# A change to a kernel

A Trainium2 kernel in raw Bass. Each change is traced through the code before it is run; then its result is given, and at the end why.

## The inputs

From the reference program:

~~~python
kernel_name = 'mk_macaron_d1_jaxref_r8_83ef56'
~~~

The reference program's inputs, by name, type and shape:

~~~text
L0_attn_x: float32 [8, 512, 128]
L0_attn_wq: float32 [128, 128]
L0_attn_bq: float32 [128]
L0_attn_wk: float32 [128, 128]
L0_attn_bk: float32 [128]
L0_attn_wv: float32 [128, 128]
L0_attn_bv: float32 [128]
L0_attn_wo: float32 [128, 128]
L0_attn_bo: float32 [128]
L0_attn_gamma: float32 [128]
L0_attn_beta: float32 [128]
L0_ffn_router_w: float32 [64, 128]
L0_ffn_w_gate: float32 [64, 128, 96]
L0_ffn_w_up: float32 [64, 128, 96]
L0_ffn_w_down: float32 [64, 96, 128]
L0_ffn_ws_gate_up: float32 [128, 192]
L0_ffn_ws_down: float32 [96, 128]
~~~

## The kernel

This version passes the check below. Parts that the changes do not touch are left out, as marked.

~~~python
from contextlib import ExitStack
import concourse.bass as bass
from concourse import mybir
F32 = mybir.dt.float32
BF16 = mybir.dt.bfloat16
U32 = mybir.dt.uint32
I32 = mybir.dt.int32
ALU = mybir.AluOpType
ACT = mybir.ActivationFunctionType
X = mybir.AxisListType.X
P = 128
def macaron_kernel(nc, x_in, wq, bq, wk, bk, wv, bv, wo, bo, gamma, beta,
                   router_w, w_gate, w_up, w_down, ws_gate_up, ws_down, out):
    B, S, D = x_in.shape
    T = B * S
    NT = T // P
    E, _, F = w_gate.shape
    K8, C = 8, 64
    NP2 = E // 2
    GT = 4
    NG = NT // GT
    NQ = E // 4
    XW = D + E
# ... lines 24 to 28 left out
    MR = P - 2
    BT = 4
    NB = T // BT
# ... lines 32 to 34 left out
    NPB = 8
    AW = 19072
    assert NH * HS == P and C * 2 == P and T % (P * GT) == 0
    x_rows = x_in.rearrange("b s d -> (b s) d")
    out_rows = out.rearrange("b s d -> (b s) d")
    xw_dram = [nc.dram_tensor(f"dispatch_rows{p}", [T, XW], F32, kind="Internal").ap() for p in range(2)]
    parts_dram = nc.dram_tensor("qk_parts", [4, NH, 2 * NPART, P, HS], BF16, kind="Internal").ap()
    ctx_dram = nc.dram_tensor("ctx", [4, P, 512], F32, kind="Internal").ap()
    acc_dram = [nc.dram_tensor(f"sums{p}", [T + 2 * P, D], F32, kind="Internal").ap() for p in range(2)]
    list_dram = [nc.dram_tensor(f"lists{p}", [E, C], F32, kind="Internal").ap() for p in range(2)]
    with ExitStack() as ctx:
# ... lines 46 to 49 left out
        def wait(eng, s, value):
            if isinstance(s, Event):
                s, value = s.sem, value + s.base
            if isinstance(value, int) and value <= 0:
                return
            eng.wait_ge(s, value)
# ... lines 56 to 74 left out
        x_sb = sb("x_sb", [P, NT, D])
        z_sb = sb("z_sb", [P, NT * D])
        xT_all = z_sb[:]
        wg_sb = sb("wg_sb", [P, E, F])
        wu_sb = sb("wu_sb", [P, E, F])
        wd_sb = sb("wd_sb", [F, E, D])
        wsgu_sb = sb("wsgu_sb", [P, 2 * F])
        wsd_sb = sb("wsd_sb", [F, D])
        rw_sb = sb("rw_sb", [E, D])
        rwT = sb("rwT", [P, E])
        ident = sb("ident", [P, P])
        identb = sb("identb", [P, P], BF16)
        weight_of = sb("weight_of", [P, P // BT], BF16)
# ... lines 88 to 91 left out
        sidx = sb("sidx", [P, NP2], U32)
        sums_sb = sb("sums_sb", [P, 4 * D])
        sum_r = [sums_sb[:, i * 2 * D:(i + 1) * 2 * D] for i in range(2)]
# ... lines 95 to 98 left out
        xn_sb = sb("xn_sb", [P, 2, GT, D])
# ... lines 100 to 108 left out
        xT_r = [carve(GT * P) for _ in range(2)]
        d_r = [carve(GT * E) for _ in range(2)]
        e_r = [carve(GT * E) for _ in range(2)]
        top_r = [carve(GT * K8) for _ in range(2)]
        w_r = [carve(GT * E) for _ in range(2)]
        m_r = [carve(GT) for _ in range(2)]
        den_r = [carve(GT) for _ in range(2)]
        lists = carve(2 * NT * E)
        key = lists[:, 0:NT * E // 2].bitcast(BF16)
        KT = lists[:, NT * E:NT * E + NB // 2]
        candidates = lists[0:E, NT * E // 2:NT * E // 2 + BT * C]
        small = lists[0:E, NT * E + NB // 2:NT * E + NB // 2 + (3 + BT) * C]
        block_top = small[:, 0:C]
        block_bits, block_key = [small[:, i * C:(i + 1) * C].bitcast(I32) for i in (1, 2)]
        block_bit = [small[:, (3 + b) * C:(4 + b) * C].bitcast(I32) for b in range(BT)]
        cand = carve(C)
        merged = carve(2 * C)
        slots = carve(C)
        kc = carve(NP2)
        tokf = carve(NP2)
        gidx = carve(NP2).bitcast(U32)
        NGB = 16
        gat = [carve(XW) for _ in range(NGB)]
        gT = [carve(2 * P) for _ in range(2)]
        sil = [carve(4 * C) for _ in range(2)]
        hid = [carve(4 * C) for _ in range(2)]
        y_r = [carve(2 * D) for _ in range(2)]
# ... lines 136 to 144 left out
        shs = [xT_r[0], xT_r[1]]
# ... lines 146 to 159 left out
        def heads(stack, rows, g):
            return stack[rows, g * 512:(g + 1) * 512]
        wqk_raw = sb("wqk_raw", [P, 2 * D])
        wqk_sb = sb("wqk_sb", [P, 2 * D])
        wv_sb = sb("wv_sb", [P, D])
        wo_sb = sb("wo_sb", [P, D])
        bqk_sb = sb("bqk_sb", [P, 2])
        bv_sb = sb("bv_sb", [P, 32])
        bo_sb = sb("bo_sb", [P, D])
        gamma_sb = sb("gamma_sb", [P, D])
        beta_sb = sb("beta_sb", [P, D])
        statz = sb("statz", [P, NT, 6])
        mvz = sb("mvz", [P, NT, 2])
        rstdz = sb("rstdz", [P, NT])
        negm = sb("negm", [P, NT])
        psum = ctx.enter_context(nc.psum_tensor("psum", [P, 8 * 512], F32))
        bank = [psum[:, i * 512:(i + 1) * 512] for i in range(8)]
        s_x = [sem(f"x_loaded{c}") for c in range(4)]
        s_wr = sem("router_loaded")
        s_wsh = sem("shared_loaded")
        s_wexp = sem("experts_loaded")
        s_cst = sem("constants_ready")
        s_cst1 = sem("constants_step")
        s_blk = sem("block_constants_ready")
        s_blk1 = sem("block_constants_step")
        s_rwp = sem("router_transposed")
        s_rws = sem("router_copied")
# ... lines 187 to 198 stand in the diff
            totals[f"xn_stored{i}"] = totals[f"weights_stored{i}"] = 16 * NG // 2
            totals[f"base_stored{i}"] = 16 * NG // 2
        for i in range(NQ // 2):
            totals[f"lists_loaded{i}"] = 16
        totals["lists_stored"] = 16
        totals["scattered"] = 16 * NP2
        for i in range(NGB):
            totals[f"gathered{i}"] = 16 * NP2 // NGB
        ffn_sems = {name: sem(name) for name in totals}
        class Event:
            def __init__(self, name, p):
                self.sem, self.base = ffn_sems[name], p * totals[name]
        class Ffn:
            def __init__(self, p):
                n = lambda s: Event(s, p)
                self.p = p
                self.stat, self.aggr, self.ve, self.rs = n("stats_done"), n("var_ready"), n("eps_added"), n("rstd_ready")
                self.xn, self.xtp, self.xts = n("xn_ready"), n("xT_in_psum"), n("xT_copied")
                self.lg, self.mx = n("logits_in_psum"), n("neg_max")
                self.top, self.rep, self.key = n("top8_found"), n("top8_marked"), n("keys_ready")
                self.ex, self.es, self.den, self.den2 = n("exp_ready"), n("masked_exp"), n("exp_sum"), n("exp_sum2")
                self.rden, self.w = n("exp_recip"), n("weights_ready")
                self.nb = n("neg_mean")
                self.xns = [n(f"xn_stored{i}") for i in range(2)]
                self.ws = [n(f"weights_stored{i}") for i in range(2)]
                self.ktp = n("keys_transposed")
                self.rnd = n("list_step")
                self.slp = n("slots_transposed")
                self.idx = n("indices_ready")
                self.shp, self.shs, self.shh = n("shared_up_in_psum"), n("shared_silu"), n("shared_hidden")
                self.shc = n("shared_up_copied")
# ... lines 230 to 236 stand in the diff
                self.sm, self.smc = n("sums_in_psum"), n("sums_copied")
                self.lst, self.lsd = n("slots_listed"), n("lists_stored")
                self.lrow = [n(f"lists_loaded{i}") for i in range(NQ // 2)]
                self.base = [n(f"base_stored{i}") for i in range(2)]
                self.sca = n("scattered")
        ffns = [Ffn(0), Ffn(1)]
        s_watt = sem("att_weights_loaded")
        s_wqk = sem("wqk_permuted")
        s_vini = sem("v_ring_filled")
        s_kini = sem("k_stacks_filled")
        s_vst = sem("v_ring_step")
        s_xl = [sem(f"x_reloaded{g}") for g in range(NG)]
        a_xc = sem("a_x_centered")
        a_stat, a_aggr, a_ve, a_rs = sem("a_stats"), sem("a_var"), sem("a_eps"), sem("a_rstd")
        a_xn = sem("a_xn_ready")
        a_zb = sem("a_residual_ready")
        a_xb = sem("a_x_plus_beta")
        a_use = sem("a_misc_written")
        a_read = sem("a_misc_read")
        a_part1, a_res1, a_part2, a_parts = sem("a_part1"), sem("a_rest1"), sem("a_part2"), sem("a_parts_ready")
        a_stk = [sem(f"a_stack_loaded{i}") for i in range(NBUF)]
        a_mrow = [sem(f"a_max_rows_loaded{i}") for i in range(NBUF)]
        a_S, a_mx = sem("a_scores_in_psum"), sem("a_max_ready")
        a_pst, a_cst = sem("a_parts_stored"), sem("a_ctx_stored")
        a_hi, a_hl = sem("a_max_high"), sem("a_max_split")
        a_ST, a_P, a_PV = sem("a_scoresT_in_psum"), sem("a_exp_ready"), sem("a_pv_done")
# ... lines 263 to 283 left out
        def _(sp):
# ... lines 285 to 288 left out
            sp.dma_start(wsgu_sb[:], ws_gate_up).then_inc(s_wsh, 16)
            sp.dma_start(wsd_sb[:], ws_down).then_inc(s_wsh, 16)
            def attention_weights():
                sp.dma_start(wv_sb[:], wv).then_inc(s_watt, 16)
                sp.dma_start(wo_sb[:], wo.rearrange("(j d) n -> d j n", d=HD)).then_inc(s_watt, 16)
                for i, (w, b) in enumerate(((wq, bq), (wk, bk))):
                    sp.dma_start(wqk_raw[:, i * D:(i + 1) * D], w).then_inc(s_watt, 16)
# ... lines 296 to 300 left out
                for t, b in ((bo_sb, bo), (gamma_sb, gamma), (beta_sb, beta)):
                    sp.dma_start(t[:], b.rearrange("(o c) -> o c", o=1).to_broadcast([P, D])).then_inc(s_watt, 16)
            def expert_weights(c):
                w, t = ((w_gate, wg_sb), (w_up, wu_sb), (w_down, wd_sb))[c // 8]
                part = slice(c % 8 * E // 8, (c % 8 + 1) * E // 8)
                sp.dma_start(t[:, part, :], w.rearrange("e k n -> k e n")[:, part, :]).then_inc(s_wexp, 16)
            def ffn(f):
                rows = xw_dram[f.p].rearrange("(i p) c -> p i c", p=P)
                def store_w(g, r):
                    wait(sp, f.w, g + 1)
                    sp.dma_start(rows[:, bass.ds(g * GT, GT), D:XW], w_r[r].rearrange("p (i e) -> p i e", i=GT))\
# ... lines 312 to 335 left out
                sp.dma_start(list_dram[f.p], slots[0:E, :]).then_inc(f.lsd.sem, 16)
                wait(sp, f.lsd, 16)
                for c in range(NQ // 2):
# ... lines 339 to 342 left out
                wait(sp, f.sca, 16 * NP2)
# ... lines 344 to 416 left out
        def _(pool):
            for i in range(2):
                pool.memset(again[i][:], 0.0).then_inc(s_again, 1)
            pool.memset(ident[:], 0.0).then_inc(s_cst1, 1)
            pool.memset(identb[:], 0.0).then_inc(s_cst1, 1)
            pool.wait_ge(s_cst1, 2)
            for t in (ident, identb):
# ... lines 424 to 426 left out
            pool.memset(weight_of[:], 0.0).then_inc(s_blk1, 1)
            for b in range(BT):
                pool.wait_ge(s_blk1, b + 1)
                pool.affine_select(out=weight_of[:], in_=weight_of[:], compare_op=ALU.not_equal, fill=float(2 ** b), base=-b,
                                   pattern=[[-BT, P // BT]], channel_multiplier=1).then_inc(s_blk1, 1)
            pool.wait_ge(s_blk1, BT + 1)
            for half in range(2):
                if half:
                    pool.wait_ge(s_blk, half)
                pool.iota(block_base[half * E:(half + 1) * E, :], pattern=[[-2 * (P // BT) << BT, NT // 2], [-1 << BT, P // BT]],
                          base=(NB - half * (P // BT)) << BT, channel_multiplier=0, **f32).then_inc(s_blk, 1)
# ... lines 438 to 440 left out
            def ffn(f):
# ... lines 442 to 447 left out
                def weights(g, r):
                    wait(pool, f.ws[r], 16 * ((g - r) // 2) if isinstance(g, int) else 8 * (g - r))
                    wait(pool, f.key, g + 1)
                    kk = key.rearrange("p (i e) -> p i e", e=E)[:, bass.ds(g * GT, GT), :]
# ... lines 452 to 455 left out
                    pool.tensor_tensor(w, w, den_r[r].unsqueeze(2).to_broadcast([P, GT, E]), ALU.mult).then_inc(f.w.sem, 1)
# ... lines 457 to 463 left out
                def shared_mul(g, r):
                    wait(pool, f.shx, g - 1)
                    wait(pool, f.shs, g + 1)
                    wait(pool, f.shc, g + 1)
                    wait(pool, f.sho, g - 1)
                    pool.tensor_tensor(shh[r][0:F, :], shs[r][0:F, :], shu[r][0:F, :], ALU.mult).then_inc(f.shh.sem, 1)
                def shared_add(g, r):
                    wait(pool, f.shh, g + 2 if not isinstance(g, int) or g + 2 < NG else NG)
                    wait(pool, f.shy, g + 1)
                    xs = x_sb[:, bass.ds(g * GT, GT), :]
                    pool.tensor_tensor(xs, xs, shy[r].rearrange("p (i d) -> p i d", i=GT), ALU.add).then_inc(f.shx.sem, 1)
                shared_mul(0, 0)
                shared_mul(1, 1)
                shared_add(0, 0)
                with pool.Fori(1, NG // 2) as i:
                    for r in range(2):
                        shared_mul(2 * i + r, r)
                        shared_add(2 * i + (r - 1), 1 - r)
                shared_add(NG - 1, 1)
                wait(pool, f.shx, NG)
                wait(pool, f.idx, 1)
                for r in range(2):
                    wait(pool, f.xns[r], 16 * (NG // 2))
                    wait(pool, f.ws[r], 16 * (NG // 2))
                    wait(pool, f.base[r], 16 * (NG // 2))
                def gather(k):
                    wait(pool, f.ys, 4 * ((k - NGB) // 2 + 1) if k >= NGB else 0)
# ... lines 491 to 503 stand in the diff
                    for j in range(2):
                        k = 2 * q + j
                        pool.indirect_dma_start(out=acc_dram[f.p], in_=sum_r[q % 2][:, j * D:(j + 1) * D], in_offset=None,
                                                out_offset=bass.IndirectOffsetOnAxis(ap=sidx[:, k:k + 1], axis=0),
                                                compute_op=ALU.add).then_inc(f.sca.sem, 16)
                if f.p == 1:
                    return
                clear_stacks()
                pool.wait_ge(s_watt, 16 * 13)
                for g in range(NG):
                    if g in (2, 4, 6):
                        center(g // 2 - 1, g // 2 - 1)
                    if g in (3, 5):
                        split(g // 2 - 1, g // 2 - 1)
            def clear_stacks():
                wait(pool, ffns[0].smc, NQ)
                for i in range(NBUF):
                    ins = pool.memset(q_st[i][:, :], 0.0)
                ins.then_inc(s_vini, 1)
                pool.memset(v_all, 0.0).then_inc(s_vst, 1)
                pool.wait_ge(s_vst, 1)
                pool.memset(v_all.rearrange("p (a c) -> p a c", c=32)[:, :, HD:2 * HD], 1.0).then_inc(s_vini, 1)
                pool.wait_ge(s_vini, 2)
            def center(t, r):
                xt = x_sb[:, bass.ds(t, 1), :].rearrange("p a d -> p (a d)")
                if isinstance(t, int) and t in (0, GT):
# ... lines 530 to 536 left out
                pool.tensor_tensor(xn_r[r % 2], xt, mv[:, bass.ds(t, 1), 0].to_broadcast([P, D]), ALU.subtract)\
                    .then_inc(a_xc, 1)
                pool.wait_ge(a_xc, t + 1)
                pool.tensor_tensor(xn_r[r % 2], xn_r[r % 2], rstd[:, bass.ds(t, 1)].to_broadcast([P, D]), ALU.mult)\
# ... lines 541 to 581 left out
        def _(dve):
# ... lines 583 to 596 left out
            def ffn(f):
# ... lines 598 to 602 left out
                def neg_max(g, r):
                    lg = bank[2 + r][:, 0:GT * E].rearrange("p (j e) -> p j e", j=GT)
                    wait(dve, f.lg, g + 1)
                    wait(dve, f.ex, g - 1)
                    dve.tensor_reduce(m_r[r], lg, X, ALU.max, negate=True).then_inc(f.mx.sem, 1)
                def top(g, r):
# ... lines 609 to 611 left out
                    kk = key.rearrange("p (i e) -> p i e", e=E)
                    wait(dve, f.ex, g + 1)
# ... lines 614 to 621 left out
                    dve.tensor_scalar(kk[:, g * GT:(g + 1) * GT, :], d, 1.5, None, ALU.is_gt).then_inc(f.key.sem, 1)
# ... lines 623 to 627 left out
                if f.p == 0:
# ... lines 629 to 635 left out
                    dve.tensor_copy(rwT[:], bank[7][:, 0:E]).then_inc(s_rws, 1)
# ... lines 637 to 640 left out
                for g in range(NG):
# ... lines 642 to 645 left out
                    neg_max(g, g % 2)
# ... lines 647 to 652 left out
                def link(ins):
                    step[0] += 1
                    ins.then_inc(f.rnd.sem, 1)
                    wait(dve, f.rnd, step[0])
                def top_list(dst, src, done=None):
                    for c in range(0, C, 8):
                        if done and c + 8 == C:
# ... lines 660 to 662 left out
                        if c + 8 < C:
                            link(dve.match_replace(src, dst[:, c:c + 8], src, 0.0))
                dve.wait_ge(s_blk, 2)
                wait(dve, f.ktp, 1)
# ... lines 667 to 669 left out
                link(dve.tensor_copy(merged[0:E, 0:C], cand[0:E, :]))
                link(dve.tensor_copy(merged[0:E, C:2 * C], cand[E:2 * E, :]))
                top_list(block_top, merged[0:E, :])
                link(dve.tensor_copy(block_bits, block_top))
                link(dve.tensor_scalar(block_key, block_bits, BT, BT.bit_length() - 1,
                                       ALU.logical_shift_right, ALU.logical_shift_left))
                for b in range(BT):
                    dve.tensor_scalar(block_bit[b], block_bits, b, 1, ALU.logical_shift_right, ALU.bitwise_and)\
                       .then_inc(f.rnd.sem, 1)
                step[0] += BT
                wait(dve, f.rnd, step[0])
                for b in range(BT):
                    dve.scalar_tensor_tensor(out=candidates[:, b * C:(b + 1) * C], in0=block_key, scalar=float(b),
                                             in1=block_bit[b], op0=ALU.subtract, op1=ALU.mult).then_inc(f.rnd.sem, 1)
                step[0] += BT
                wait(dve, f.rnd, step[0])
                top_list(slots[0:E, :], candidates, f.lst)
                wait(dve, f.slp, 1)
                both = bank[6][0:C, 0:E].rearrange("c (k two) -> c k two", two=2)
                link(dve.tensor_copy(kc[0:C, :], both[:, :, 0]))
                link(dve.tensor_copy(kc[C:P, :], both[:, :, 1]))
                link(dve.tensor_scalar(tokf, kc, -1.0, float(T), ALU.mult, ALU.add))
                dve.tensor_scalar(gidx, tokf, float(T - 1), None, ALU.min).then_inc(f.idx.sem, 1)
                def match(q):
                    r = q % 2
                    cols = list_row[:, q * 2 * P:(q + 1) * 2 * P]
                    wait(dve, f.lrow[q // 2], 16)
                    wait(dve, f.sm, q - 1)
                    dve.tensor_scalar(same[r][:, 0:P], cols[:, 0:P], kc[:, 2 * q:2 * q + 1], None, ALU.is_equal).then_inc(f.eq.sem, 1)
                    dve.tensor_scalar(same[r][:, P:3 * P], cols, kc[:, 2 * q + 1:2 * q + 2], None, ALU.is_equal).then_inc(f.eq.sem, 1)
                    wait(dve, f.eq, 2 * q + 2)
                    wait(dve, f.row, q - 1)
                    for rows, j, first, count in ((slice(C, P), 0, 0, C), (slice(0, C), 1, P, P), (slice(C, P), 1, P, P + C)):
                        dve.tensor_reduce(again[r][rows, j:j + 1], same[r][rows, first:first + count], X, ALU.max)\
                           .then_inc(f.dup.sem, 1)
                    wait(dve, f.dup, 3 * q + 3)
                    row, spared = row_f[r][:, 0:2], row_f[r][:, 2:4]
                    dve.scalar_tensor_tensor(out=row, in0=again[r][:], scalar=float(T), in1=tokf[:, 2 * q:2 * q + 2],
                                             op0=ALU.mult, op1=ALU.max).then_inc(f.rst.sem, 1)
                    wait(dve, f.rst, 2 * q + 1)
                    dve.scalar_tensor_tensor(out=spared, in0=row, scalar=float(T), in1=spare[:],
                                             op0=ALU.is_equal, op1=ALU.mult).then_inc(f.rst.sem, 1)
                    wait(dve, f.rst, 2 * q + 2)
                    dve.tensor_tensor(sidx[:, 2 * q:2 * q + 2], row, spared, ALU.add).then_inc(f.row.sem, 1)
# ... lines 714 to 719 stand in the diff
                def sum_copy(q):
                    r = q % 2
                    wait(dve, f.sm, q + 1)
                    wait(dve, f.sca, 16 * 2 * (q - 1))
                    dve.tensor_copy(sum_r[r], bank[6 + r][:, 0:2 * D]).then_inc(f.smc.sem, 1)
                dve.wait_ge(s_again, 2)
                match(0)
                hidden(0)
                match(1)
                for q in range(NP2 // 2):
                    r = q % 2
                    if q + 1 < NP2 // 2:
                        hidden(q + 1)
                    sum_copy(q)
                    if q + 2 < NQ:
                        match(q + 2)
                def next_stats(g):
                    dve.wait_ge(s_xl[g], 16)
                    for j in range(GT):
                        dve.bn_stats(stats[:, bass.ds(g * GT + j, 1), :].rearrange("p a c -> p (a c)"),
                                     x_sb[:, bass.ds(g * GT + j, 1), :].rearrange("p a d -> p (a d)")).then_inc(a_stat, 1)
                if f.p == 1:
                    return
                for i in range(NBUF):
                    if i == 2:
                        wait(dve, f.sca, 16 * NP2)
                    ins = dve.memset(k_st[i][:, :], -1.0)
                ins.then_inc(s_kini, 1)
                dve.wait_ge(s_watt, 16 * 13)
                for i in range(2):
                    dve.tensor_copy(wqk_sb[:, i * D:(i + 1) * D].rearrange("k (d j) -> k d j", d=HD),
                                    wqk_raw[:, i * D:(i + 1) * D].rearrange("k (j d) -> k d j", d=HD)).then_inc(s_wqk, 1)
                for g in range(NG):
                    next_stats(g)
# ... lines 754 to 829 left out
                                         op0=ALU.mult, op1=ALU.mult).then_inc(a_znm, 1)
                dve.wait_ge(a_xb, NT)
                for g in range(NG):
                    z = z_sb[:, g * GT * P:(g + 1) * GT * P].rearrange("p (i d) -> p i d", i=GT)
                    xs = x_sb[:, g * GT:(g + 1) * GT, :]
                    dve.wait_ge(a_fin1, g + 1)
                    dve.tensor_tensor(xs, xs, z, ALU.add).then_inc(a_fin, 1)
                    dve.wait_ge(a_fin, g + 1)
                    token_stats(ffns[1], g)
            ffn(ffns[0])
            attention()
            ffn(ffns[1])
        @block.scalar
        def _(act):
            def ffn(f):
                def normalise(g, r):
                    wait(act, f.nb, g + 1)
                    wait(act, f.xns[r], 16 * (g // 2))
                    wait(act, f.xtp, g - 1)
                    for j in range(GT):
                        t = g * GT + j
                        ins = act.activation(xn_sb[:, r, j, :], x_sb[:, t, :], ACT.Identity,
                                             scale=rstd[:, t:t + 1], bias=negm[:, t:t + 1])
                    ins.then_inc(f.xn.sem, 1)
                    wait(act, f.xn, g + 1)
                    act.dma_start(xw_dram[f.p].rearrange("(i p) c -> p i c", p=P)[:, g * GT:(g + 1) * GT, 0:D],
# ... lines 856 to 863 stand in the diff
                    wait(act, f.es, g - 1)
                    wait(act, f.rep, GT * (g - 1))
                    for j in range(GT):
                        ins = act.activation(e_r[r][:, j * E:(j + 1) * E], bank[2 + r][:, j * E:(j + 1) * E], ACT.Exp,
                                             bias=m_r[r][:, j:j + 1])
                    ins.then_inc(f.ex.sem, 1)
                normalise(0, 0)
                normalise(1, 1)
                transposed(0, 0)
                for g in range(NG):
                    if g + 2 < NG:
                        normalise(g + 2, g % 2)
                    if g + 1 < NG:
                        transposed(g + 1, (g + 1) % 2)
                    exps(g, g % 2)
                def shared_up(g, r):
                    wait(act, f.shp, g + 1)
                    wait(act, f.shh, g - 1)
                    act.activation(shs[r][0:F, :], bank[r][0:F, :], ACT.Silu).then_inc(f.shs.sem, 1)
                    act.activation(shu[r][0:F, :], bank[2 + r][0:F, :], ACT.Copy).then_inc(f.shc.sem, 1)
                def shared_out(g, r):
                    wait(act, f.sho, g + 1)
                    wait(act, f.shx, g - 1)
                    act.activation(shy[r], bank[4 + r][:], ACT.Copy, scale=0.5).then_inc(f.shy.sem, 1)
                shared_up(0, 0)
                shared_up(1, 1)
                shared_out(0, 0)
                with act.Fori(1, NG // 2) as i:
                    for r in range(2):
                        shared_up(2 * i + r, r)
                        shared_out(2 * i + (r - 1), 1 - r)
                shared_out(NG - 1, 1)
                def weigh(q):
                    r = q % 2
                    wait(act, f.y, q + 1)
                    wait(act, f.sm, q - 1)
                    for j in range(2):
                        k = 2 * q + j
                        for half in range(2):
                            rows = slice(half * C, (half + 1) * C)
# ... lines 904 to 920 stand in the diff
                    act.activation(xTt_r[r % 2], bank[7][:, 0:P], ACT.Copy).then_inc(a_read, 1)
                def qk_copy(t, r):
                    act.wait_ge(a_use, use("q", t) + 1)
                    wait(act, a_parts, t - 1)
                    for i in range(2):
                        ins = act.activation(qk_r[r % 2][:, i * P:(i + 1) * P], bank[7][:, i * P:(i + 1) * P],
                                             ACT.Identity, bias=bqk_sb[:, i:i + 1])
                    ins.then_inc(a_read, 1)
                def max_copy(t, r):
                    act.wait_ge(a_use, use("m", t) + 1)
                    if not isinstance(t, int) or t >= 2:
                        act.wait_ge(a_mrow[(r - 2) % NBUF], lap(t - 2, (r - 2) % NBUF, NBUF, 16))
                    act.activation(mT_r[r % 2], bank[7][0:32, 0:P // 2].bitcast(BF16), ACT.Copy).then_inc(a_read, 1)
                def ctx_copy(t, r):
                    act.wait_ge(a_PV, 4 * t + 4)
                    if not isinstance(t, int) or t >= 2:
                        act.wait_ge(a_cd[r % 2], lap(t - 2, r % 2, 2, 16 * 2))
                    act.activation(ctx_r[r % 2], bank[6][:, :], ACT.Copy).then_inc(a_cx, 1)
                def step(n, r, end=NT):
                    mid = not isinstance(n, int)
                    for tau in range(16):
                        kt, g = tau // 4, tau % 4
                        act.wait_ge(a_ST, 16 * n + (tau + 1))
                        if g == 0:
                            wait(act, a_PV, 4 * n + (kt - 1))
                        act.activation(p_r[tau % NPB], bank[4 + tau % 2][:, :], ACT.Exp, scale=SCALE).then_inc(a_P, 1)
# ... lines 947 to 949 left out
                            max_copy(n + 1, (r + 1) % NBUF)
                        if tau == 5 and (mid or n >= 1):
                            ctx_copy(n - 1, (r - 1) % NBUF)
                        if tau == 7 and (mid or n + 4 < end):
                            qk_copy(n + 4, r)
                for t in range(NBUF):
                    xT_copy(t, t)
                    qk_copy(t, t)
                max_copy(0, 0)
                for n in range(NBUF):
                    step(n, n)
                with act.Fori(1, NT // NBUF - 1) as i:
                    for r in range(NBUF):
                        step(NBUF * i + r, r)
                for n in range(NT - NBUF, NT):
                    step(n, n % NBUF)
                ctx_copy(NT - 1, (NT - 1) % NBUF)
                act.wait_ge(a_znm, 1)
                for t in range(NT):
                    z = z_sb[:, t * P:(t + 1) * P]
                    act.activation(z, z, ACT.Identity, scale=rstdz[:, t:t + 1], bias=negm[:, t:t + 1]).then_inc(a_zn, 1)
            ffn(ffns[0])
            attention()
            ffn(ffns[1])
        @block.tensor
        def _(pe):
# ... lines 976 to 990 stand in the diff
                if f.p == 0:
                    pe.wait_ge(s_rws, 1)
                for g in range(NG):
# ... lines 994 to 1007 stand in the diff
                              start=True, stop=True)
                    pe.matmul(bank[2 + r][0:F, :], wsgu_sb[:, F:2 * F], xT_all[:, bass.ds(g * (GT * P), GT * P)],
                              start=True, stop=True).then_inc(f.shp.sem, 1)
                def down(g, r):
                    wait(pe, f.shh, g + 1)
                    wait(pe, f.shy, g - 1)
                    for j in range(GT):
# ... lines 1015 to 1023 stand in the diff
                    down(2 * i - 1, 1)
                    up(2 * i + 1, 1)
                    down(2 * i, 0)
                down(NG - 1, 1)
                wait(pe, f.lst, 1)
                pe.transpose(bank[6][0:C, 0:E], slots[0:E, :], ident[0:E, 0:E]).then_inc(f.slp.sem, 1)
                pe.wait_ge(s_wexp, 16 * 24)
                def slots_t(q):
                    r = q % 2
                    wait(pe, f.gts, q - 1)
                    for j in range(2):
                        k = 2 * q + j
                        wait(pe, f.gat[k % NGB], 16 * (k // NGB + 1))
                        ins = pe.transpose(bank[r][:, j * P:(j + 1) * P], gat[k % NGB][:, 0:D], ident[:])
                    ins.then_inc(f.gtp.sem, 1)
                def down_e(q):
                    r = q % 2
                    wait(pe, f.hid, q + 1)
                    wait(pe, f.ys, 4 * (q - 1))
                    for j in range(2):
                        for half in range(2):
                            e = 4 * q + 2 * j + half
                            rows = slice(half * C, (half + 1) * C)
                            ins = pe.matmul(bank[4 + r][rows, j * D:(j + 1) * D],
                                            hid[r][0:F, (2 * j + half) * C:(2 * j + half + 1) * C], wd_sb[:, e, :],
                                            start=True, stop=True)
                    ins.then_inc(f.y.sem, 1)
                def sums(q):
                    r = q % 2
                    a, b = same[r][:, 0:P], same[r][:, P:3 * P]
                    wait(pe, f.eq, 2 * q + 2)
                    wait(pe, f.ys, 4 * q + 4)
                    wait(pe, f.smc, q - 1)
                    pe.matmul(bank[6 + r][:, 0:D], a, y_r[r][:, 0:D], start=True, stop=False)
                    pe.matmul(bank[6 + r][:, 0:D], b[:, 0:P], y_r[r][:, D:2 * D], start=False, stop=True)
                    pe.matmul(bank[6 + r][:, D:2 * D], b[:, P:2 * P], y_r[r][:, D:2 * D], start=True, stop=True)\
                      .then_inc(f.sm.sem, 1)
# ... lines 1061 to 1085 stand in the diff
            def attention():
                def misc(kind, t):
                    i = use(kind, t)
                    wait(pe, a_read, i)
                def xT(t, r):
                    pe.wait_ge(a_xn, t + 1)
                    misc("x", t)
                    pe.transpose(bank[7][:, 0:P], xn_r[r % 2], ident[:]).then_inc(a_use, 1)
                def qk(t, r):
                    misc("q", t)
                    for i in range(2):
                        ins = pe.matmul(bank[7][:, i * P:(i + 1) * P], wqk_sb[:, i * D:(i + 1) * D], xTt_r[r % 2],
                                        start=True, stop=True)
                    ins.then_inc(a_use, 1)
                def v(t, r):
                    misc("v", t)
                    for g in range(NH):
                        for jj in range(4):
                            ins = pe.matmul(bank[7][jj * 32:(jj + 1) * 32, g * 32:(g + 1) * 32],
                                            xTt_r[r % 2][:, g * HS:(g + 1) * HS],
                                            wv_sb[:].rearrange("e (k jj d) -> e jj k d", k=4, jj=4)[:, jj, :, :],
                                            start=True, stop=True, tile_position=(0, jj * 32))
                    ins.then_inc(a_use, 1)
                def maxT(t, r):
                    pe.wait_ge(a_hl, t + 1)
                    misc("m", t)
                    pe.transpose(bank[7][0:32, 0:P // 2].bitcast(BF16), mhl_r[r % 2], identb[:]).then_inc(a_use, 1)
                def proj(t, r):
                    pe.wait_ge(a_ct, t + 1)
                    misc("o", t)
                    pe.matmul(bank[7][:, 0:D], cT_r[r % 2], wo_sb[:], start=True, stop=True).then_inc(a_use, 1)
                def scores(t, r, tau):
# ... lines 1118 to 1122 left out
                    rows = slice(0, MR)
                    ins = pe.matmul(bank[tau % 4][:, :], heads(q_st[r], rows, g)[:, qt * P:(qt + 1) * P],
                                    heads(k_st[r], rows, g), start=True, stop=True)
                    if tau % 2:
                        ins.then_inc(a_S, 1)
                def scores_t(t, r, tau):
# ... lines 1129 to 1132 left out
                    rows = slice(0, P)
                    keys = heads(k_st[r], rows, g)[:, kt * P:(kt + 1) * P]
                    pe.matmul(bank[4 + tau % 2][:, :], keys, heads(q_st[r], rows, g), start=True, stop=True)\
                      .then_inc(a_ST, 1)
                def pv(t, r, kt):
# ... lines 1138 to 1141 left out
                    for g in range(NH):
                        ins = pe.matmul(bank[6][32 * g:32 * g + 32, :], v_r[r][:, g, kt, :], p_r[(4 * kt + g) % NPB],
                                        start=(kt == 0), stop=(kt == 3), tile_position=(0, 32 * g))
                    ins.then_inc(a_PV, 1)
# ... lines 1146 to 1167 left out
                wait(pe, ffns[0].smc, NQ)
# ... lines 1169 to 1212 left out
~~~

## The check

Each version is built for the chip and then run in the instruction-level simulator with its race detector on. The run must end, and the outputs must be finite and agree with the reference within bounds. A version can fail by a data race, a semaphore race, a deadlock, NaN or inf, wrong values, a read of memory that it has not written, or a refusal by the build. The simulator fills memory that was never written with NaN and refuses most reads of bytes that still belong to an earlier tile.

## Change 1, to the kernel above

~~~diff
--- before.py
+++ after.py
@@ -187,12 +187,12 @@
         s_again = sem("again_cleared")
         s_out = sem("out_stored")
         totals = dict(stats_done=NT, var_ready=NT, eps_added=NG, rstd_ready=NG,
-                      xn_ready=NG, xT_in_psum=NG, xT_copied=2 * NG, logits_in_psum=NG, neg_max=NG,
+                      xn_ready=NG, xT_in_psum=NG, xT_copied=NG, logits_in_psum=NG, neg_max=NG,
                       top8_found=NT, top8_marked=NT, keys_ready=NG, exp_ready=NG, masked_exp=NG, exp_sum=NG, exp_sum2=NG,
                       exp_recip=NG, weights_ready=NG, keys_transposed=1, list_step=61,
                       slots_transposed=1, indices_ready=1, shared_up_in_psum=NG, shared_up_copied=NG, shared_silu=NG, shared_hidden=NG,
                       shared_out_in_psum=NG, shared_out_copied=NG, shared_added=NG, neg_mean=NG, slotsT_in_psum=NP2 // 2, slotsT_copied=NP2 // 2,
-                      gate_up_in_psum=NP2 // 2, silu_ready=NP2 // 2, hidden_ready=NP2 // 2, y_in_psum=NP2 // 2,
+                      gate_in_psum=NP2 // 2, gate_up_in_psum=NP2 // 2, silu_ready=NP2 // 2, hidden_ready=NP2 // 2, y_in_psum=NP2 // 2,
                       y_weighted=2 * NP2, pairs_matched=2 * NQ, repeats_found=3 * NQ, rows_step=2 * NQ, rows_ready=NQ, sums_in_psum=NQ,
                       sums_copied=NQ, slots_listed=1)
         for i in range(2):
@@ -230,7 +230,7 @@
                 self.sho, self.shy, self.shx = n("shared_out_in_psum"), n("shared_out_copied"), n("shared_added")
                 self.gat = [n(f"gathered{i}") for i in range(NGB)]
                 self.gtp, self.gts = n("slotsT_in_psum"), n("slotsT_copied")
-                self.gu, self.sil, self.hid = n("gate_up_in_psum"), n("silu_ready"), n("hidden_ready")
+                self.ga, self.gu, self.sil, self.hid = n("gate_in_psum"), n("gate_up_in_psum"), n("silu_ready"), n("hidden_ready")
                 self.y, self.ys = n("y_in_psum"), n("y_weighted")
                 self.eq, self.dup = n("pairs_matched"), n("repeats_found")
                 self.rst, self.row = n("rows_step"), n("rows_ready")
@@ -491,13 +491,12 @@
                     pool.indirect_dma_start(out=gat[k % NGB], out_offset=None, in_=xw_dram[f.p],
                                             in_offset=bass.IndirectOffsetOnAxis(ap=gidx[:, k:k + 1], axis=0),
                                             ).then_inc(f.gat[k % NGB].sem, 16)
-                LEAD = 12
-                for k in range(LEAD):
+                ahead = lambda q: min(NP2, 12 + (5 * q + 2) // 3)
+                for k in range(ahead(0)):
                     gather(k)
                 for q in range(NQ):
-                    for k in (2 * q + LEAD, 2 * q + LEAD + 1):
-                        if k < NP2:
-                            gather(k)
+                    for k in range(ahead(q), ahead(q + 1)):
+                        gather(k)
                     wait(pool, f.row, q + 1)
                     wait(pool, f.smc, q + 1)
                     wait(pool, f.sca, 16 * 2 * q)
@@ -714,6 +713,7 @@
                 def hidden(q):
                     r = q % 2
                     wait(dve, f.sil, q + 1)
+                    wait(dve, f.gu, q + 1)
                     wait(dve, f.y, q - 1)
                     dve.tensor_tensor(hid[r][0:F, :], sil[r][0:F, :], bank[2 + r][0:F, 4 * C:8 * C],
                                       ALU.mult).then_inc(f.hid.sem, 1)
@@ -856,8 +856,6 @@
                                   xn_sb[:, r, :, :]).then_inc(f.xns[r].sem, 16)
                 def transposed(g, r):
                     wait(act, f.xtp, g + 1)
-                    wait(act, f.lg, g - 1)
-                    act.activation(xT_r[r], bank[r][:], ACT.Copy).then_inc(f.xts.sem, 1)
                     act.activation(xT_all[:, g * GT * P:(g + 1) * GT * P], bank[r][:], ACT.Copy).then_inc(f.xts.sem, 1)
                 def exps(g, r):
                     wait(act, f.mx, g + 1)
@@ -904,17 +902,25 @@
                             col = D + 2 * k + half
                             act.activation(y_r[r][rows, j * D:(j + 1) * D], bank[4 + r][rows, j * D:(j + 1) * D], ACT.Copy,
                                            scale=gat[k % NGB][rows, col:col + 1]).then_inc(f.ys.sem, 1)
-                for q in range(NP2 // 2):
+                def slots_copy(q):
                     r = q % 2
                     wait(act, f.gtp, q + 1)
                     wait(act, f.gu, q - 1)
                     act.activation(gT[r], bank[r][:, 0:2 * P], ACT.Copy).then_inc(f.gts.sem, 1)
-                    wait(act, f.gu, q + 1)
+                def silu(q):
+                    r = q % 2
+                    wait(act, f.ga, q + 1)
                     wait(act, f.hid, q - 1)
                     act.activation(sil[r][0:F, :], bank[2 + r][0:F, 0:4 * C], ACT.Silu).then_inc(f.sil.sem, 1)
-                    if q:
-                        weigh(q - 1)
-                weigh(NQ - 1)
+                slots_copy(0)
+                silu(0)
+                slots_copy(1)
+                for q in range(NQ):
+                    if q + 1 < NQ:
+                        silu(q + 1)
+                    weigh(q)
+                    if q + 2 < NQ:
+                        slots_copy(q + 2)
             def attention():
                 def xT_copy(t, r):
                     act.wait_ge(a_use, use("x", t) + 1)
@@ -976,15 +982,16 @@
             def ffn(f):
                 def transposes(g, r):
                     wait(pe, f.xn, g + 1)
-                    wait(pe, f.xts, 2 * (g - 1))
+                    wait(pe, f.xts, g - 1)
                     for j in range(GT):
                         ins = pe.transpose(bank[r][:, j * P:(j + 1) * P], xn_sb[:, r, j, :], ident[:])
                     ins.then_inc(f.xtp.sem, 1)
                 def logits(g, r):
-                    wait(pe, f.xts, 2 * g + 1)
+                    wait(pe, f.xts, g + 1)
                     wait(pe, f.ex, g - 1)
                     for j in range(GT):
-                        ins = pe.matmul(bank[2 + r][:, j * E:(j + 1) * E], xT_r[r][:, j * P:(j + 1) * P], rwT[:],
+                        t = g * GT + j
+                        ins = pe.matmul(bank[2 + r][:, j * E:(j + 1) * E], xT_all[:, t * P:(t + 1) * P], rwT[:],
                                         start=True, stop=True)
                     ins.then_inc(f.lg.sem, 1)
                 transposes(0, 0)
@@ -994,14 +1001,6 @@
                     if g + 1 < NG:
                         transposes(g + 1, (g + 1) % 2)
                     logits(g, g % 2)
-                pe.wait_ge(s_blk1, BT + 1)
-                for u in range(NT // 2):
-                    if u % 4 == 0:
-                        wait(pe, f.key, (2 * u + 8) // GT)
-                    ins = pe.matmul(bank[7][:, u * (P // BT):(u + 1) * (P // BT)], key[:, u * P:(u + 1) * P], weight_of[:],
-                                    start=True, stop=True)
-                ins.then_inc(f.ktp.sem, 1)
-                pe.wait_ge(s_wsh, 32)
                 def up(g, r):
                     wait(pe, f.shc, g - 1)
                     pe.matmul(bank[r][0:F, :], wsgu_sb[:, 0:F], xT_all[:, bass.ds(g * (GT * P), GT * P)],
@@ -1015,9 +1014,18 @@
                         ins = pe.matmul(bank[4 + r][:, j * D:(j + 1) * D], shh[r][0:F, j * P:(j + 1) * P], wsd_sb[:],
                                         start=True, stop=True)
                     ins.then_inc(f.sho.sem, 1)
-                wait(pe, f.xts, 2 * NG)
+                pe.wait_ge(s_wsh, 32)
+                wait(pe, f.ex, NG - 1)
                 up(0, 0)
+                wait(pe, f.ex, NG)
                 up(1, 1)
+                pe.wait_ge(s_blk1, BT + 1)
+                for u in range(NT // 2):
+                    if u % 4 == 0:
+                        wait(pe, f.key, (2 * u + 8) // GT)
+                    ins = pe.matmul(bank[7][:, u * (P // BT):(u + 1) * (P // BT)], key[:, u * P:(u + 1) * P], weight_of[:],
+                                    start=True, stop=True)
+                ins.then_inc(f.ktp.sem, 1)
                 down(0, 0)
                 with pe.Fori(1, NG // 2) as i:
                     up(2 * i, 0)
@@ -1061,25 +1069,33 @@
                 wait(pe, f.shc, NG)
                 wait(pe, f.shy, NG)
                 wait(pe, f.idx, 1)
-                slots_t(0)
-                for q in range(NP2 // 2):
+                def gate(q):
                     r = q % 2
                     wait(pe, f.gts, q + 1)
                     wait(pe, f.hid, q - 1)
-                    for w, off in ((wg_sb, 0), (wu_sb, 4 * C)):
-                        for m in range(4):
-                            ins = pe.matmul(bank[2 + r][0:F, off + m * C:off + (m + 1) * C], w[:, 4 * q + m, :],
-                                            gT[r][:, m * C:(m + 1) * C], start=True, stop=True)
+                    for m in range(4):
+                        ins = pe.matmul(bank[2 + r][0:F, m * C:(m + 1) * C], wg_sb[:, 4 * q + m, :],
+                                        gT[r][:, m * C:(m + 1) * C], start=True, stop=True)
+                    ins.then_inc(f.ga.sem, 1)
+                def up_e(q):
+                    r = q % 2
+                    for m in range(4):
+                        ins = pe.matmul(bank[2 + r][0:F, (4 + m) * C:(5 + m) * C], wu_sb[:, 4 * q + m, :],
+                                        gT[r][:, m * C:(m + 1) * C], start=True, stop=True)
                     ins.then_inc(f.gu.sem, 1)
-                    if q + 1 < NP2 // 2:
-                        slots_t(q + 1)
-                    if q:
-                        down_e(q - 1)
-                    if q > 1:
-                        sums(q - 2)
-                down_e(NP2 // 2 - 1)
-                sums(NQ - 2)
-                sums(NQ - 1)
+                slots_t(0)
+                gate(0)
+                up_e(0)
+                slots_t(1)
+                for q in range(NQ):
+                    if q + 1 < NQ:
+                        gate(q + 1)
+                    down_e(q)
+                    if q + 1 < NQ:
+                        up_e(q + 1)
+                    if q + 2 < NQ:
+                        slots_t(q + 2)
+                    sums(q)
             pe.wait_ge(s_cst, 2)
             pe.wait_ge(s_wr, 16)
             pe.transpose(bank[7][:, 0:E], rw_sb[:], ident[0:E, 0:E]).then_inc(s_rwp, 1)
~~~

### Trace

1. The hunks, in order.
- Totals: `xT_copied` goes from `2 * NG` to `NG`; a new semaphore `gate_in_psum` with total `NP2 // 2`.
- `Ffn`: new event `self.ga`.
- Pool gather loop: the fixed `LEAD` becomes `ahead(q)`; touches `gat[k % 16]`, `f.ys`, `f.gat`.
- DVE `hidden`: adds `wait(dve, f.gu, q + 1)`.
- ACT `transposed`: drops `wait(act, f.lg, g - 1)` and the copy into `xT_r[r]`; one `xts` increment per group.
- ACT expert loop: split into `slots_copy`, `silu` (now waits on `f.ga`), `weigh`; banks 0 to 5.
- PE `transposes`, `logits`: `xts` counts halved; `logits` reads `xT_all`.
- PE key matmuls into `bank[7]` move behind `up(1, 1)`; `wait(pe, f.xts, 2 * NG)` is replaced by waits on `f.ex`.
- PE expert loop: `gate` and `up_e` write the two halves of `bank[2 + r]`, with separate increments.

2. Sizes. The lines fixing D, E and F are left out. `both` views `bank[6][0:C, 0:E]`, `cand[E:2 * E, :]` needs 2E ≤ 128, and `wait(pe, s_wexp, 16 * 24)` splits E in eighths. E = 64 fits `key[:, u * P:(u + 1) * P]` holding two tiles. That gives NP2 = 32 and NQ = 16 = NP2 // 2. `8 * C` = 512 fp32 columns, exactly one bank, so gate columns 0..255 and up columns 256..511 lie in the same bank.

3. Totals. `transposed` now increments `xts` once for each of NG groups, matching `xT_copied=NG`. `gate` runs for q = 0 and q + 1 = 1..15, 16 increments, matching `NP2 // 2` = 16. `up_e` also gives 16. The second pass has correct bases.

4. Does `logits` read written bytes? `logits(g)` waits `xts >= g + 1`, raised by the ACT copy into `xT_all[:, g * GT * P:(g + 1) * GT * P]`; it reads tiles t = 4g..4g+3, columns 512g..512g+511, the same range. `transposes(g)` waits `xts >= g - 1`, which is the copy of group g − 2 out of `bank[r]`. For g = 2 that is count 1, group 0's copy. The removed `f.lg` wait guarded reuse of `xT_r[r]`, and each group now has its own range of `xT_all`. This closes.

5. `up(0, 0)` and `up(1, 1)`. They write banks 0, 2 and 1, 3. With the last groups NG − 2 (r = 0) and NG − 1 (r = 1), `ex >= NG - 1` means `exps(NG - 2)` has finished reading bank 2, and `ex >= NG` covers bank 3. DVE's `neg_max` read precedes `exps` through `f.mx`. `logits(NG - 1)` already waited `xts >= NG` on the PE queue, so banks 0, 1 were drained and `xT_all` is complete. Whether DVE `top` reads banks 2, 3 after `f.ex` is in lines left out; the key waits that used to precede `up` no longer do. `shared_up(0)` writes `shs[0]`, which is `xT_r[0]`, now read by nobody earlier.

6. Key matmuls after `up(1, 1)`. They wait on `f.key`, raised by DVE `top`, which waits on `f.ex`; nothing there needs `down(0, 0)`. No cycle arises from the move.

7. Gather schedule. `ahead(0)` = 12, `ahead(1)` = 14, `ahead(2)` = 16, `ahead(3)` = 17, `ahead(4)` = 19, `ahead(12)` = min(32, 32) = 32. Every k from 0 to 31 is gathered once. Does a gather wait on something that needs a later Pool scatter? At q = 2, `gather(16)` waits `ys >= 4`, `weigh(0)`. At q = 11, `ahead(11)` = 31, `gather(31)` waits `ys >= 32`, `weigh(7)`. These are earlier rounds. PE needs `slots_t(q + 2)`, k up to 2q + 5, in round q. At q = 13 that is k = 31, issued at Pool round 11 before its scatter. At q = 8 it is k = 21, issued in Pool round 5 (`ahead(6)` = 22). Gathers stay ahead.

8. Deadlock in the expert pipeline? PE order: `slots_t(0)`, `gate(0)`, `up_e(0)`, `slots_t(1)`, `gate(1)`, `down_e(0)`, `up_e(1)`, `slots_t(2)`, `sums(0)`. ACT order: `slots_copy(0)`, `silu(0)`, `slots_copy(1)`, `silu(1)`, `weigh(0)`, `slots_copy(2)`. DVE order: `match(0)`, `hidden(0)`, `match(1)`, `hidden(1)`, `sum_copy(0)`. `down_e(0)` needs `hid >= 1`: `hidden(0)` needs `sil >= 1` and `gu >= 1`, both earlier. `hidden(1)` needs `gu >= 2` from `up_e(1)`, which needs nothing further. `sums(0)` needs `ys >= 4` from `weigh(0)`, after `y >= 1`. `slots_copy(2)` needs `gu >= 1`. The pattern repeats with shifted counts and every wait is satisfiable.

9. Is `bank[2 + r]` touched by two engines at once? The lines:
- ACT: `wait(act, f.ga, q + 1)` then `act.activation(sil[r][0:F, :], bank[2 + r][0:F, 0:4 * C], ACT.Silu)`.
- PE: `up_e` writes `bank[2 + r][0:F, (4 + m) * C:(5 + m) * C]` and contains no wait.

For q = 0: the last matmul of `gate(0)` raises `ga` to 1. ACT starts `silu(0)`, reading bank 2, partitions 0..F−1, columns 0..255. PE's next instructions are the four matmuls of `up_e(0)`, writing bank 2, partitions 0..F−1, columns 256..511. No wait stands between `gate(0)` and `up_e(0)`, and no PE function waits on `f.sil`. Before the change, `silu` waited on `f.gu`, raised after all eight matmuls; that wait is gone. The Trainium skill's page "PSUM — Partial Sum Buffer" states that two engines on one bank and quadrant collide even at different addresses, and that PSUM is to be guarded by bank and quadrant, not by address. The partitions are identical here, so the PE write and the ACT read are an unordered pair on bank 2.

10. Later trips. `up_e(1)` follows `down_e(0)`, whose waits are `hid >= 1` and `ys >= -4` (skipped). `hid >= 1` implies `silu(0)` only, so `silu(1)` on bank 3 is unordered against `up_e(1)`. For q = 15, `down_e(14)` waits `hid >= 15` and `ys >= 52`, `weigh(12)`, which precedes `silu(15)` on ACT. The pair is unordered on every trip, in both passes.

11. Remaining bank 2/3 accesses. `gate(q)` waits `hid >= q - 1`, so DVE's read for q − 2 has finished before either half is rewritten. `hidden(q)` waits on both `sil` and `gu`, so DVE's read of columns 256..511 follows ACT's read and PE's writes. `gT[r]` is rewritten by `slots_copy(q + 2)` after `gu >= q + 1`, past its last reader `up_e(q)`. These close.

12. Weighing. Counts, totals and queue orders hold, with no cycle and no unwritten read. The one fault shown by printed lines is `up_e(q)` writing `bank[2 + r]` while `silu(q)` may read the same bank and quadrants, unordered on every schedule, first met at q = 0 of the first pass. The open point of step 5 would be of the same kind. The forecast is a data race, a PSUM bank conflict on bank 2.

Verdict before the run: it fails with a data race (chance of passing: 10 in 100).

### Result

The version failed with a data race.

~~~text
PsumBankConflict: PSUM bank conflict (core 0): Activation READ(psum) and the earlier PE WRITE(psum) both use PSUM bank 2, partitions 0-31, and nothing orders them: the earlier instruction is PE instruction #140 and engine Activation is only synchronized with PE instructions through #136.
Prior Instruction I-6178 :  PE Matmult out=[dt.float32@psum_set+1472:[[4096, 96], [1, 64]]] in=[dt.float32@arena_set+10352:[[19072, 128], [1, 64]], dt.float32@wu_sb_set+288:[[6144, 128], [1, 96]]] start_tensor_calc=True stop_tensor_calc=True tile_size=(128, 128) tile_position=(0, 0)  update:S[gate_up_in_psum]++1
Current Instruction I-4546 : ACT Activation wait:S[gate_in_psum]>=1 out=[dt.float32@arena_set+10672:[[19072, 96], [1, 256]]] in=[dt.float32@psum_set+1024:[[4096, 96], [1, 256]], 0, 1, 0] func=ActivationFunctionType.Silu  update:S[silu_ready]++1
~~~

## Trying a fix

Step 9 found it: I-6178 is a matmul of `up_e(0)`, I-4546 is `silu(0)`, both on bank 2. `gate_in_psum` covers PE only through #136, not #140. `up_e(q)` must wait for `f.sil`; returning `silu` to `f.gu` would undo the split.

~~~diff
--- before.py
+++ after.py
@@ -1079,4 +1079,5 @@
                     ins.then_inc(f.ga.sem, 1)
                 def up_e(q):
+                    wait(pe, f.sil, q + 1)
                     r = q % 2
                     for m in range(4):
~~~

Each `up_e(q)` now starts after `silu(q)` has read its bank, and `hidden(q)` still waits for both. `silu(q + 1)` needs `gate(q + 1)` and `hidden(q)`, both independent of `up_e(q + 1)`, and precedes `weigh(q)`, so no cycle arises. No total changes. The risk is a later fault hidden behind this one, in later trips or the second pass, likely small. Chance of passing: 88 in 100.

The patched version passed the check.

The pass bears out the cause in the simulator; the patched version was not run on a chip. The patch cures the fault, since PE now waits for the Silu. It gives up overlap of `up_e(q)` with `silu(q)`; `silu(q + 1)` may still overlap `down_e(q)`. The forecast's "`silu(q + 1)` needs `gate(q + 1)` and `hidden(q)`" is off by one trip for `hidden`: `gate(q + 1)` and `silu(q + 1)` both wait for `hid >= q`, raised by `hidden(q - 1)`.

## Why change 1 failed

Disjoint columns do not separate two engines: the check demands an order between their accesses by bank and partitions. The Trainium skill's page "PSUM — Partial Sum Buffer" gives the same rule by bank and quadrant, with an error status and wrong reads. On a chip the two would collide whenever they overlap in time (not run). In the original kernel the Silu waited on `f.gu`, raised after all eight matmuls.

The trace in hindsight. The forecast was right. Step 9 decided it and named the reported pair; step 10 rightly extends it to later trips.

Step 2 misquotes a line, which reads `pe.wait_ge(s_wexp, 16 * 24)`. It also says that the lines fixing D, E and F are left out; `B, S, D = x_in.shape` and `E, _, F = w_gate.shape` are printed, and so are the shapes of the inputs. It inferred E = 64 from uses; the message's row of 6144 = 64 × 96 for `wu_sb` agrees.

Step 5 left open whether DVE `top` reads banks 2 and 3 in left-out lines. The patched version leaves `up(0, 0)` and `up(1, 1)` as the change made them and passed, so the check found no conflict there.

To carry over. When one matmul group is split so that a reader is released after its first part, check whether the later part writes the same PSUM bank and quadrant; disjoint columns do not separate them.
